# A change to a kernel

A Trainium2 kernel in Tile for eight cores. Each change is traced through the code before it is run; then its result is given, and at the end why.

## The kernel

This version passes the check below. Lines that stand in the diff are not repeated here, as marked.

~~~python
from concourse import mybir
from concourse.masks import make_identity
from concourse.libnrt import (
    PhysicalAddress,
    get_dma_mask_from_physical,
    logical_to_physical_core_id,
)
BF = mybir.dt.bfloat16
F32 = mybir.dt.float32
ALU = mybir.AluOpType
ACT = mybir.ActivationFunctionType
P = 128
NC = 8
D = 256
LN_EPS = 1e-5
SHARD = ("core_a", "core_b", "hbm")
def input_shard_spec():
    return {"x": (SHARD, None, None), "adj": (SHARD, None, None)}
def kernel(tc, ins, outs):
    nc = tc.nc
    out = outs[0]
    x, adj = ins["x"], ins["adj"]
    with (
        tc.sbuf_pool(name="sb", bufs=1) as sb,
        tc.sbuf_pool(name="wk", bufs=3) as wk,
        tc.psum_pool(name="ps", bufs=1) as ps,
        nc.allow_low_precision("bf16 matmul operands"),
        nc.allow_non_contiguous_dma("bias columns"),
    ):
        def mmtile(name):
            return ps.tile([P, 512], F32, name=name, tag="mm", bufs=4)
        def mmtile_bf(name):
# ... lines 33 to 344 stand in the diff
                def phys(rank, arm=arm, r=r):
                    return logical_to_physical_core_id(arm.logical - r + rank, arm.node_id_4, trn_type="TRN2")
                root = phys(0)
                if r == 0:
                    cc.wait_entry_barrier(synchronizes=[l[:] for l in land])
                    inc = sum(bin(get_dma_mask_from_physical(phys(s), root)).count("1") for s in range(1, 8))
                    for c in range(NC):
                        nc.gpsimd.dma_start(out=out[0, c * P:(c + 1) * P, :], in_=outc[c][:])
                        cc.wait_inc(cc.sems[c], inc, acquire=[land[c][:]])
                        nc.gpsimd.dma_start(out=out[1:8, c * P:(c + 1) * P, :].rearrange("r p d -> p r d"), in_=land[c][:, 1:8, :])
                else:
                    pa = PhysicalAddress.from_phys(root, node_id=arm.node_id_4)
                    mask = get_dma_mask_from_physical(arm.pa.phys, root)
                    for c in range(NC):
                        cc.remote_dma(land[c][:, r, :], outc[c][:], remote_sem=cc.sems[c], pid=pa.pnc, routing_id=pa.rid, dma_engine_mask=mask)
~~~

## The check

Each version is built for the chip and then run in the instruction-level simulator with its race detector on. The run must end, and the outputs must be finite and agree with the reference within bounds. A version can fail by a data race, a semaphore race, a deadlock, NaN or inf, wrong values, a read of memory that it has not written, or a refusal by the build. The simulator fills memory that was never written with NaN and refuses most reads of bytes that still belong to an earlier tile. Tile gives a tile its slot at its first write; tiles of one tag take their slots in the order in which the code first writes them, while other ready work may be reordered; a deadlock over slots is found when the kernel is built.

## Change 1, to the kernel above

~~~diff
--- before.py
+++ after.py
@@ -33,312 +33,474 @@
             return ps.tile([P, 1024], BF, name=name, tag="mm", bufs=4)
         def acctile(name, w=512):
             return ps.tile([P, w], F32, name=name, tag="acc", bufs=4)
+        V, S, G, T, SY = nc.vector, nc.scalar, nc.gpsimd, nc.tensor, nc.sync
+        S.preload_act_table_set("natural_log_exp_and_others")
+        order = tc.manual_schedule()
+        order.__enter__()
         xin = sb.tile([P, NC, D], BF, name="xin")
         xr = x[0].rearrange("(c p) d -> p c d", p=P)
-        for g in range(2):
-            nc.sync.dma_start(out=xin[:, 4 * g:4 * g + 4, :], in_=xr[:, 4 * g:4 * g + 4, :])
         wq = sb.tile([P, 2, 257], BF, name="wq")
         wkk = sb.tile([P, 2, D], BF, name="wkk")
         bkc = sb.tile([P, 2], BF, name="bkc")
-        nc.scalar.dma_start(out=wq[:, :, 0:256], in_=ins["L0_gnn_Wq_w"][:].rearrange("(o p) d -> p o d", p=P))
-        nc.scalar.dma_start(out=wkk[:], in_=ins["L0_gnn_Wk_w"][:].rearrange("(o p) d -> p o d", p=P))
+        adjn = [sb.tile([P, 1024], BF, name=f"adjn{c}") for c in range(NC)]
+        wv = sb.tile([P, 2, D], BF, name="wv")
+        bvb = sb.tile([P, D], BF, name="bvb")
+        SY.dma_start(out=xin[:, 0:4, :], in_=xr[:, 0:4, :])
+        S.dma_start(out=wq[:, :, 0:256], in_=ins["L0_gnn_Wq_w"][:].rearrange("(o p) d -> p o d", p=P))
+        S.dma_start(out=wkk[:], in_=ins["L0_gnn_Wk_w"][:].rearrange("(o p) d -> p o d", p=P))
+        SY.dma_start(out=xin[:, 4:8, :], in_=xr[:, 4:8, :])
+        for c in range(4):
+            SY.dma_start(out=adjn[c][:], in_=adj[0, c * P:(c + 1) * P, :])
+        SY.dma_start(out=wv[:], in_=ins["L0_gnn_Wv_w"][:].rearrange("(o p) d -> p o d", p=P))
+        SY.dma_start(out=bvb[:], in_=ins["L0_gnn_Wv_b"][:].unsqueeze(0).to_broadcast([P, D]))
+        for c in range(4, NC):
+            SY.dma_start(out=adjn[c][:], in_=adj[0, c * P:(c + 1) * P, :])
         ident = sb.tile([P, P], BF, name="ident")
         make_identity(nc, ident[:])
-        nc.gpsimd.dma_start(out=wq[:, :, 256], in_=ins["L0_gnn_Wq_b"][:].rearrange("(o p) -> p o", p=P))
-        nc.gpsimd.dma_start(out=bkc[:], in_=ins["L0_gnn_Wk_b"][:].rearrange("(o p) -> p o", p=P))
-        adjn = [sb.tile([P, 1024], BF, name=f"adjn{c}") for c in range(NC)]
-        for c in range(NC):
-            nc.sync.dma_start(out=adjn[c][:], in_=adj[0, c * P:(c + 1) * P, :])
-        wv = sb.tile([P, 2, D], BF, name="wv")
-        nc.gpsimd.dma_start(out=wv[:], in_=ins["L0_gnn_Wv_w"][:].rearrange("(o p) d -> p o d", p=P))
-        bvb = sb.tile([P, D], BF, name="bvb")
-        nc.gpsimd.dma_start(out=bvb[:], in_=ins["L0_gnn_Wv_b"][:].unsqueeze(0).to_broadcast([P, D]))
+        G.dma_start(out=wq[:, :, 256], in_=ins["L0_gnn_Wq_b"][:].rearrange("(o p) -> p o", p=P))
+        G.dma_start(out=bkc[:], in_=ins["L0_gnn_Wk_b"][:].rearrange("(o p) -> p o", p=P))
         w1 = sb.tile([P, 2, D], BF, name="w1")
-        nc.gpsimd.dma_start(out=w1[:], in_=ins["L1_gnn_w"][:].rearrange("(f p) o -> p f o", p=P))
+        SY.dma_start(out=w1[:], in_=ins["L1_gnn_w"][:].rearrange("(f p) o -> p f o", p=P))
         w2 = sb.tile([P, 2, 512], BF, name="w2")
-        nc.gpsimd.dma_start(out=w2[:], in_=ins["L2_gnn_W"][:].rearrange("(o p) f -> p o f", p=P))
-        wv3 = sb.tile([P, 2, D], BF, name="wv3")
-        nc.gpsimd.dma_start(out=wv3[:], in_=ins["L3_gnn_Wv"][:].rearrange("(f p) o -> p f o", p=P))
-        awb = sb.tile([P, 512], BF, name="awb")
-        nc.gpsimd.dma_start(out=awb[:], in_=ins["L3_gnn_aw"][:, :].rearrange("a b -> b a").to_broadcast([P, 512]))
-        bv3b = sb.tile([P, D], BF, name="bv3b")
-        nc.gpsimd.dma_start(out=bv3b[:], in_=ins["L3_gnn_bv"][:].unsqueeze(0).to_broadcast([P, D]))
-        abb = sb.tile([P, 1], BF, name="abb")
-        nc.gpsimd.dma_start(out=abb[:], in_=ins["L3_gnn_ab"][:].unsqueeze(0).to_broadcast([P, 1]))
+        SY.dma_start(out=w2[:], in_=ins["L2_gnn_W"][:].rearrange("(o p) f -> p o f", p=P))
         wk3 = sb.tile([P, 3, 2, D], BF, name="wk3")
-        for k in range(3):
-            nc.gpsimd.dma_start(out=wk3[:, k], in_=ins["L3_gnn_Wk"][k].rearrange("(f p) o -> p f o", p=P))
-        bk3 = sb.tile([P, 3, D], BF, name="bk3")
-        for k in range(3):
-            nc.gpsimd.dma_start(out=bk3[:, k], in_=ins["L3_gnn_bk"][k:k + 1].to_broadcast([P, D]))
-        def ln_pair(xa, c0, h, tag):
+        SY.dma_start(out=wk3[:].rearrange("p k f o -> p (k f) o"), in_=ins["L3_gnn_Wk"][:].rearrange("k (f p) o -> p (k f) o", p=P))
+        epsc = sb.tile([P, 1], F32, name="epsc")
+        V.memset(epsc[:], LN_EPS)
+        ones = sb.tile([P, P], BF, name="ones")
+        V.memset(ones[:], 1.0)
+        vaug = sb.tile([P, NC, 257], BF, name="vaug")
+        V.memset(vaug[:, :, 256:257], 1.0)
+        g2 = sb.tile([P, NC, 257], BF, name="g2")
+        V.memset(g2[:, :, 256:257], 1.0)
+        def stats(xa, c0, tag):
             st = wk.tile([P, 2, 6], F32, name=f"st{tag}", tag="st")
             mv = wk.tile([P, 2, 2], F32, name=f"mv{tag}", tag="mv")
             for k in range(2):
-                nc.vector.bn_stats(out=st[:, k, :], in_=xa[:, c0 + k, :])
-                nc.vector.bn_aggr(out=mv[:, k, :], in_=st[:, k, :])
+                V.bn_stats(out=st[:, k, :], in_=xa[:, c0 + k, :])
+                V.bn_aggr(out=mv[:, k, :], in_=st[:, k, :])
             rstd = wk.tile([P, 2], F32, name=f"rstd{tag}", tag="rstd")
-            lnv = wk.tile([P, 2], F32, name=f"lnv{tag}", tag="lnv")
-            nc.scalar.activation(out=lnv[:], in_=mv[:, :, 1], func=ACT.Ln, bias=epsc[:], scale=1.0)
-            nc.scalar.activation(out=rstd[:], in_=lnv[:], func=ACT.Exp, scale=-0.5)
+            G.tensor_scalar(out=rstd[:], in0=mv[:, :, 1], scalar1=LN_EPS, scalar2=-0.5, op0=ALU.add, op1=ALU.pow)
+            return mv, rstd
+        def norm(xa, c0, h, tag):
+            mv, rstd = stats(xa, c0, tag)
             nmr = wk.tile([P, 2], F32, name=f"nmr{tag}", tag="nmr")
-            nc.vector.scalar_tensor_tensor(out=nmr[:], in0=mv[:, :, 0], scalar=-1.0, in1=rstd[:], op0=ALU.mult, op1=ALU.mult)
-            for k in range(2):
-                nc.scalar.activation(out=h[:, c0 + k, :], in_=xa[:, c0 + k, :], func=ACT.Relu, bias=nmr[:, k:k + 1], scale=rstd[:, k:k + 1])
-        epsc = sb.tile([P, 1], F32, name="epsc")
-        nc.vector.memset(epsc[:], LN_EPS)
+            G.scalar_tensor_tensor(out=nmr[:], in0=mv[:, :, 0], scalar=-1.0, in1=rstd[:], op0=ALU.mult, op1=ALU.mult)
+            for k in range(2):
+                S.activation(out=h[:, c0 + k, :], in_=xa[:, c0 + k, :], func=ACT.Relu, bias=nmr[:, k:k + 1], scale=rstd[:, k:k + 1])
         h0 = sb.tile([P, NC, D], BF, name="h0", tag="h", bufs=2)
-        for g in range(4):
-            ln_pair(xin, 2 * g, h0, f"a{g}")
-        def transpose_half(h, hT, half, ev):
-            pt = mmtile_bf(f"pt{half}")
+        h0T = sb.tile([P, 2, 1024], BF, name="h0T", tag="hT", bufs=2)
+        def norm0(c0):
+            mv, rstd = stats(xin, c0, f"a{c0}")
+            return lambda: [V.tensor_scalar(out=h0[:, c0 + k, :], in0=xin[:, c0 + k, :], scalar1=mv[:, k, 0:1], scalar2=rstd[:, k:k + 1], op0=ALU.subtract, op1=ALU.mult) for k in range(2)]
+        def tr(h, c0, n, name):
+            pt = mmtile_bf(name)
             for d in range(2):
+                for k in range(n):
+                    T.transpose(out=pt[:, (d * n + k) * P:(d * n + k + 1) * P], in_=h[:, c0 + k, d * P:(d + 1) * P], identity=ident[:])
+            return pt[:, 0:2 * n * P].rearrange("p (d n) -> p d n", d=2)
+        mt = sb.tile([P, 2, D], BF, name="mt")
+        qk = sb.tile([P, 2], BF, name="qk")
+        wvt = sb.tile([P, 2, D], BF, name="wvt")
+        kb = sb.tile([P, 2], F32, name="kb")
+        kpT = sb.tile([P, 2, 1024], BF, name="kpT")
+        tk = sb.tile([P, NC], F32, name="tk")
+        x0b = sb.tile([P, NC, D], F32, name="x0b", tag="xa")
+        x1 = sb.tile([P, NC, D], F32, name="x1", tag="xb")
+        h1 = sb.tile([P, NC, D], BF, name="h1", tag="h", bufs=2)
+        adjT = [[sb.tile([P, 2, 512], BF, name=f"adjT{half}_{q}") for q in range(4)] for half in range(2)]
+        def aT(mc, half):
+            return adjT[half][mc // 2][:, mc % 2, :]
+        def tr_adj(half, q, eng, acc=False):
+            pa = ps.tile([P, 1024], BF, name=f"pa{half}{q}", tag="acc", bufs=4) if acc else mmtile_bf(f"pa{half}{q}")
+            for m in range(2):
+                mc = 2 * q + m
                 for k in range(4):
-                    nc.tensor.transpose(out=pt[:, d * 512 + k * P:d * 512 + (k + 1) * P], in_=h[:, half * 4 + k, d * P:(d + 1) * P], identity=ident[:])
-            src = pt[:].rearrange("p (d n) -> p d n", d=2)
-            dst = hT[:, :, half * 512:(half + 1) * 512]
-            if ev == "v":
-                nc.vector.tensor_copy(out=dst, in_=src)
+                    T.transpose(out=pa[:, m * 512 + k * P:m * 512 + (k + 1) * P], in_=adjn[half * 4 + k][:, mc * P:(mc + 1) * P], identity=ident[:])
+            src = pa[:].rearrange("p (m n) -> p m n", m=2)
+            if eng == "v":
+                V.tensor_copy(out=adjT[half][q][:], in_=src)
             else:
-                nc.scalar.copy(out=dst, in_=src)
-        mt = sb.tile([P, 2, D], BF, name="mt")
-        wvt = sb.tile([P, 2, 257], BF, name="wvt")
-        kb = sb.tile([P, 2], F32, name="kb")
+                S.copy(out=adjT[half][q][:], in_=src)
+        def kprime(half, eng):
+            for i in range(2):
+                pkp = mmtile(f"pkp{half}{i}")
+                for d in range(2):
+                    T.matmul(pkp[:], lhsT=mt[:, d, i * P:(i + 1) * P], rhs=h0T[:, d, half * 512:(half + 1) * 512], start=(d == 0), stop=(d == 1))
+                dst = kpT[:, i, half * 512:(half + 1) * 512]
+                if eng[i] == "v":
+                    V.tensor_scalar(out=dst, in0=pkp[:], scalar1=kb[:, i:i + 1], scalar2=None, op0=ALU.add)
+                else:
+                    S.activation(out=dst, in_=pkp[:], func=ACT.Identity, bias=kb[:, i:i + 1], scale=1.0)
+        def keybias(half):
+            pq = mmtile(f"pq{half}")
+            for c in range(4):
+                for d in range(2):
+                    cc = half * 4 + c
+                    T.matmul(pq[:, c:c + 1], lhsT=h0T[:, d, cc * P:(cc + 1) * P], rhs=qk[:, d:d + 1], start=(d == 0), stop=(d == 1))
+            V.tensor_copy(out=tk[:, half * 4:half * 4 + 4], in_=pq[:, 0:4])
+        def values(pr, eng):
+            pv = mmtile(f"pv{pr}")
+            for k in range(2):
+                c = 2 * pr + k
+                for d in range(2):
+                    T.matmul(pv[:, k * 256:(k + 1) * 256], lhsT=h0T[:, d, c * P:(c + 1) * P], rhs=wvt[:, d, :], start=(d == 0), stop=(d == 1))
+            src = pv[:].rearrange("p (c d) -> p c d", c=2)
+            if eng == "v":
+                V.tensor_copy(out=vaug[:, 2 * pr:2 * pr + 2, 0:256], in_=src)
+            else:
+                S.copy(out=vaug[:, 2 * pr:2 * pr + 2, 0:256], in_=src)
+        wT = {}
+        po = {}
+        def score(half, k):
+            pst = mmtile(f"ps{half}{k}")
+            for d in range(2):
+                T.matmul(pst[:], lhsT=kpT[:, d, k * P:(k + 1) * P], rhs=h0T[:, d, half * 512:(half + 1) * 512], start=(d == 0), stop=(d == 1))
+            ex = wk.tile([P, 512], BF, name=f"ex{half}{k}", tag="ex")
+            S.activation(out=ex[:], in_=pst[:], func=ACT.Exp, bias=tk[:, k:k + 1], scale=1.0)
+            w = wk.tile([P, 512], BF, name=f"w{half}{k}", tag="w", bufs=6)
+            V.tensor_tensor(out=w[:], in0=ex[:], in1=aT(k, half), op=ALU.mult)
+            wT[half, k] = w
+        def pv_mm(half, i, k):
+            if (half, i) not in po:
+                po[half, i] = acctile(f"po{half}{i}", 257)
+            T.matmul(po[half, i][:], lhsT=wT[half, k][:, i * P:(i + 1) * P], rhs=vaug[:, k, :], start=(k == 0), stop=(k == NC - 1))
+        def pv(half, k):
+            for i in range(4):
+                pv_mm(half, i, k)
+        def epi0(half, i):
+            c = half * 4 + i
+            rs = wk.tile([P, 1], F32, name=f"rs{c}", tag="rs")
+            V.reciprocal(out=rs[:], in_=po[half, i][:, 256:257])
+            V.scalar_tensor_tensor(out=x1[:, c, :], in0=po[half, i][:, 0:256], scalar=rs[:], in1=x0b[:, c, :], op0=ALU.mult, op1=ALU.add)
+        n0, n2 = norm0(0), norm0(2)
         for i in range(2):
             pm = mmtile(f"pm{i}")
             for o in range(2):
-                nc.tensor.matmul(pm[:, 0:257], lhsT=wkk[:, o, i * P:(i + 1) * P], rhs=wq[:, o, :], start=(o == 0), stop=(o == 1))
-            nc.vector.tensor_copy(out=mt[:, i, :], in_=pm[:, 0:256])
-            nc.vector.tensor_copy(out=wvt[:, i, 256:257], in_=pm[:, 256:257])
+                T.matmul(pm[:, 0:257], lhsT=wkk[:, o, i * P:(i + 1) * P], rhs=wq[:, o, :], start=(o == 0), stop=(o == 1))
+            S.copy(out=mt[:, i, :], in_=pm[:, 0:256])
+            S.copy(out=qk[:, i:i + 1], in_=pm[:, 256:257])
         pk = mmtile("pk")
         for i in range(2):
             for o in range(2):
-                nc.tensor.matmul(pk[:, i:i + 1], lhsT=wq[:, o, i * P:(i + 1) * P], rhs=bkc[:, o:o + 1], start=(o == 0), stop=(o == 1))
-        nc.vector.tensor_copy(out=kb[:], in_=pk[:, 0:2])
-        h0T = sb.tile([P, 2, 1024], BF, name="h0T", tag="hT", bufs=2)
-        transpose_half(h0, h0T, 0, "v")
-        transpose_half(h0, h0T, 1, "v")
-        kpT = sb.tile([P, 2, 1024], BF, name="kpT")
-        for half in range(2):
-            for i in range(2):
-                pkp = mmtile(f"pkp{half}{i}")
-                for d in range(2):
-                    nc.tensor.matmul(pkp[:], lhsT=mt[:, d, i * P:(i + 1) * P], rhs=h0T[:, d, half * 512:(half + 1) * 512], start=(d == 0), stop=(d == 1))
-                nc.scalar.activation(out=kpT[:, i, half * 512:(half + 1) * 512], in_=pkp[:], func=ACT.Identity, bias=kb[:, i:i + 1], scale=1.0)
+                T.matmul(pk[:, i:i + 1], lhsT=wq[:, o, i * P:(i + 1) * P], rhs=bkc[:, o:o + 1], start=(o == 0), stop=(o == 1))
+        S.copy(out=kb[:], in_=pk[:, 0:2])
+        n0()
+        n2()
+        def h0_tr(half):
+            src = tr(h0, 4 * half, 4, f"pt{half}")
+            V.tensor_scalar(out=h0T[:, 0, half * 512:(half + 1) * 512], in0=src[:, 0, :], scalar1=0.0, scalar2=None, op0=ALU.max)
+            S.activation(out=h0T[:, 1, half * 512:(half + 1) * 512], in_=src[:, 1, :], func=ACT.Relu)
+        h0_tr(0)
+        kprime(0, "vs")
+        keybias(0)
         pvw = mmtile_bf("pvw")
         for o in range(2):
             for d in range(2):
-                nc.tensor.transpose(out=pvw[:, d * 256 + o * P:d * 256 + (o + 1) * P], in_=wv[:, o, d * P:(d + 1) * P], identity=ident[:])
-        nc.vector.tensor_copy(out=wvt[:, :, 0:256], in_=pvw[:, 0:512].rearrange("p (d o) -> p d o", d=2))
-        adjT = [[sb.tile([P, 2, 512], BF, name=f"adjT{half}_{q}") for q in range(4)] for half in range(2)]
-        def aT(mc, half):
-            return adjT[half][mc // 2][:, mc % 2, :]
-        def adj_transpose(half):
-            for q in range(4):
-                pa = mmtile_bf(f"pa{half}{q}")
-                for mm in range(2):
-                    mc = 2 * q + mm
-                    for k in range(4):
-                        nc.tensor.transpose(out=pa[:, mm * 512 + k * P:mm * 512 + (k + 1) * P], in_=adjn[half * 4 + k][:, mc * P:(mc + 1) * P], identity=ident[:])
-                if q % 2:
-                    nc.scalar.copy(out=adjT[half][q][:], in_=pa[:].rearrange("p (m n) -> p m n", m=2))
-                else:
-                    nc.vector.tensor_copy(out=adjT[half][q][:], in_=pa[:].rearrange("p (m n) -> p m n", m=2))
-        adj_transpose(0)
-        vaug = sb.tile([P, NC, 257], BF, name="vaug")
-        nc.vector.memset(vaug[:, :, 256:257], 1.0)
-        tk = sb.tile([P, NC], F32, name="tk")
+                T.transpose(out=pvw[:, d * 256 + o * P:d * 256 + (o + 1) * P], in_=wv[:, o, d * P:(d + 1) * P], identity=ident[:])
+        tr_adj(0, 0, "v", acc=True)
+        score(0, 0)
+        S.copy(out=wvt[:], in_=pvw[:, 0:512].rearrange("p (d o) -> p d o", d=2))
+        n4, n6 = norm0(4), norm0(6)
+        n4()
+        n6()
+        score(0, 1)
+        tr_adj(0, 1, "v", acc=True)
+        values(0, "s")
+        h0_tr(1)
+        score(0, 2)
         for c in range(NC):
-            pv = mmtile(f"pv{c}")
-            for d in range(2):
-                nc.tensor.matmul(pv[:, 0:257], lhsT=h0T[:, d, c * P:(c + 1) * P], rhs=wvt[:, d, :], start=(d == 0), stop=(d == 1))
-            nc.vector.tensor_copy(out=vaug[:, c, 0:256], in_=pv[:, 0:256])
-            nc.vector.tensor_copy(out=tk[:, c:c + 1], in_=pv[:, 256:257])
-        x0b = sb.tile([P, NC, D], F32, name="x0b", tag="xa")
-        for c in range(NC):
-            nc.gpsimd.tensor_tensor(out=x0b[:, c, :], in0=xin[:, c, :], in1=bvb[:], op=ALU.add)
-        deg = sb.tile([P, NC], F32, name="deg")
-        scr = sb.tile([P, 1024], BF, name="scr")
-        x1 = sb.tile([P, NC, D], F32, name="x1", tag="xb")
-        h1 = sb.tile([P, NC, D], BF, name="h1", tag="h", bufs=2)
-        adj_done = False
-        for half in range(2):
-            if half == 1:
-                adj_transpose(1)
-            po = [acctile(f"po{half}{i}", 257) for i in range(4)]
-            wT = []
-            for k in range(NC):
-                pst = mmtile(f"ps{half}{k}")
-                for d in range(2):
-                    nc.tensor.matmul(pst[:], lhsT=kpT[:, d, k * P:(k + 1) * P], rhs=h0T[:, d, half * 512:(half + 1) * 512], start=(d == 0), stop=(d == 1))
-                ex = wk.tile([P, 512], BF, name=f"ex{half}{k}", tag="ex")
-                nc.scalar.activation(out=ex[:], in_=pst[:], func=ACT.Exp, bias=tk[:, k:k + 1], scale=1.0)
-                w = wk.tile([P, 512], BF, name=f"w{half}{k}", tag="w", bufs=4)
-                nc.vector.tensor_tensor(out=w[:], in0=ex[:], in1=aT(k, half), op=ALU.mult)
-                wT.append(w)
-                for i in range(4):
-                    nc.tensor.matmul(po[i][:], lhsT=w[:, i * P:(i + 1) * P], rhs=vaug[:, k, :], start=(k == 0), stop=(k == NC - 1))
-            for i in range(4):
-                c = half * 4 + i
-                rs = wk.tile([P, 1], F32, name=f"rs{c}", tag="rs")
-                nc.vector.reciprocal(out=rs[:], in_=po[i][:, 256:257])
-                nc.vector.scalar_tensor_tensor(out=x1[:, c, :], in0=po[i][:, 0:256], scalar=rs[:], in1=x0b[:, c, :], op0=ALU.mult, op1=ALU.add)
-                if i % 2:
-                    ln_pair(x1, c - 1, h1, f"b{c}")
-        def agg_half_mm(acc, h, half, mcs):
+            G.tensor_tensor(out=x0b[:, c, :], in0=xin[:, c, :], in1=bvb[:], op=ALU.add)
+        kprime(1, "vs")
+        tr_adj(0, 2, "v", acc=True)
+        score(0, 3)
+        keybias(1)
+        values(1, "s")
+        tr_adj(0, 3, "v", acc=True)
+        pv(0, 0)
+        score(0, 4)
+        values(2, "v")
+        pv(0, 1)
+        score(0, 5)
+        pv(0, 2)
+        values(3, "v")
+        pv(0, 3)
+        score(0, 6)
+        pv(0, 4)
+        score(0, 7)
+        pv(0, 5)
+        tr_adj(1, 0, "v")
+        pv(0, 6)
+        score(1, 0)
+        pv(0, 7)
+        tr_adj(1, 1, "s")
+        score(1, 1)
+        epi0(0, 0)
+        epi0(0, 1)
+        score(1, 2)
+        epi0(0, 2)
+        epi0(0, 3)
+        pv(1, 0)
+        tr_adj(1, 2, "s")
+        score(1, 3)
+        pv(1, 1)
+        norm(x1, 0, h1, "b0")
+        score(1, 4)
+        pv(1, 2)
+        tr_adj(1, 3, "v")
+        score(1, 5)
+        pv(1, 3)
+        norm(x1, 2, h1, "b2")
+        score(1, 6)
+        pv(1, 4)
+        score(1, 7)
+        degb = sb.tile([P, 1024], F32, name="degb")
+        pdeg = {}
+        def deg_mm(half, mcs):
+            if half not in pdeg:
+                pdeg[half] = mmtile(f"pdeg{half}")
+            for mc in mcs:
+                T.matmul(pdeg[half][:], lhsT=ones[:], rhs=aT(mc, half), start=(mc == 0), stop=(mc == NC - 1))
+        def deg_ev(half):
+            sl = degb[:, half * 512:(half + 1) * 512]
+            V.tensor_scalar(out=sl, in0=pdeg[half][:], scalar1=1e-6, scalar2=None, op0=ALU.max)
+            V.reciprocal(out=sl, in_=sl)
+        deg_mm(0, range(0, 4))
+        for i in range(4):
+            for k in range(5, NC):
+                pv_mm(1, i, k)
+            if i < 2:
+                epi0(1, i)
+        norm(x1, 4, h1, "b4")
+        for i in range(2, 4):
+            epi0(1, i)
+        norm(x1, 6, h1, "b6")
+        def agg(acc, h, half, mcs):
             for mc in mcs:
                 for f in range(2):
-                    nc.tensor.matmul(acc[half][f][:], lhsT=h[:, mc, f * P:(f + 1) * P], rhs=aT(mc, half), start=(mc == 0), stop=(mc == NC - 1))
-        for c in range(NC):
-            nc.scalar.activation(out=scr[:], in_=adjn[c][:], func=ACT.Copy, accum_out=deg[:, c:c + 1])
+                    T.matmul(acc[half][f][:], lhsT=h[:, mc, f * P:(f + 1) * P], rhs=aT(mc, half), start=(mc == 0), stop=(mc == NC - 1))
         x2 = sb.tile([P, NC, D], F32, name="x2", tag="xa")
         h2 = sb.tile([P, NC, D], BF, name="h2", tag="h", bufs=2)
         acc = [[acctile(f"ag1{half}{f}") for f in range(2)] for half in range(2)]
-        agg_half_mm(acc, h1, 0, range(0, 4))
-        agg_half_mm(acc, h1, 1, range(0, 4))
-        agg_half_mm(acc, h1, 0, range(4, 8))
-        agg_half_mm(acc, h1, 1, range(4, 8))
-        for half in range(2):
+        ags = {}
+        def ev1(half):
             ag = wk.tile([P, 2, 512], BF, name=f"ag1s{half}", tag="ag", bufs=2)
-            nc.scalar.copy(out=ag[:, 0, :], in_=acc[half][0][:])
-            nc.vector.tensor_copy(out=ag[:, 1, :], in_=acc[half][1][:])
-            for pr in range(2):
-                pw = mmtile(f"pw1{half}{pr}")
-                for k in range(2):
-                    for f in range(2):
-                        nc.tensor.matmul(pw[:, k * 256:(k + 1) * 256], lhsT=ag[:, f, (2 * pr + k) * P:(2 * pr + k + 1) * P], rhs=w1[:, f, :], start=(f == 0), stop=(f == 1))
-                c0 = half * 4 + pr * 2
-                nc.vector.tensor_tensor(out=x2[:, c0:c0 + 2, :], in0=pw[:].rearrange("p (c d) -> p c d", c=2), in1=x1[:, c0:c0 + 2, :], op=ALU.add)
-                ln_pair(x2, c0, h2, f"c{c0}")
-        rdeg = sb.tile([P, NC], F32, name="rdeg")
-        nc.vector.tensor_scalar(out=rdeg[:], in0=deg[:], scalar1=1e-6, scalar2=None, op0=ALU.max)
-        nc.vector.reciprocal(out=rdeg[:], in_=rdeg[:])
-        ones = sb.tile([P, P], BF, name="ones")
-        nc.vector.memset(ones[:], 1.0)
-        rdb = sb.tile([P, 1024], F32, name="rdb")
-        for half in range(2):
-            prd = mmtile(f"prd{half}")
-            for k in range(4):
-                dg = wk.tile([P, P], BF, name=f"dg{half}{k}", tag="dg")
-                c = half * 4 + k
-                nc.vector.tensor_scalar(out=dg[:], in0=ident[:], scalar1=rdeg[:, c:c + 1], scalar2=None, op0=ALU.mult)
-                nc.tensor.matmul(prd[:, k * P:(k + 1) * P], lhsT=ones[:], rhs=dg[:], start=True, stop=True)
-            nc.vector.tensor_copy(out=rdb[:, half * 512:(half + 1) * 512], in_=prd[:])
+            S.copy(out=ag[:, 0, :], in_=acc[half][0][:])
+            V.tensor_copy(out=ag[:, 1, :], in_=acc[half][1][:])
+            ags[half] = ag
+        def out1(half, pr):
+            ag = ags[half]
+            pw = mmtile(f"pw1{half}{pr}")
+            for k in range(2):
+                for f in range(2):
+                    T.matmul(pw[:, k * 256:(k + 1) * 256], lhsT=ag[:, f, (2 * pr + k) * P:(2 * pr + k + 1) * P], rhs=w1[:, f, :], start=(f == 0), stop=(f == 1))
+            c0 = half * 4 + pr * 2
+            V.tensor_tensor(out=x2[:, c0:c0 + 2, :], in0=pw[:].rearrange("p (c d) -> p c d", c=2), in1=x1[:, c0:c0 + 2, :], op=ALU.add)
+            norm(x2, c0, h2, f"c{c0}")
+        agg(acc, h1, 0, range(0, 4))
+        deg_mm(0, range(4, 8))
+        deg_ev(0)
+        agg(acc, h1, 1, range(0, 4))
+        u = sb.tile([P, 2, 2], F32, name="u")
+        uscr = sb.tile([P, D], F32, name="uscr")
+        ub = sb.tile([P, 2], F32, name="ub")
+        ubs = sb.tile([P, 3], F32, name="ubs")
+        usm = sb.tile([P, 2, 4], BF, name="usm")
+        u2b = sb.tile([P, 2, P], BF, name="u2b")
+        bks = sb.tile([P, D], F32, name="bks")
+        wv3 = sb.tile([P, 2, D], BF, name="wv3")
+        awb = sb.tile([P, 512], BF, name="awb")
+        bv3b = sb.tile([P, D], BF, name="bv3b")
+        abb = sb.tile([P, 1], BF, name="abb")
+        bk3 = sb.tile([P, 3, D], BF, name="bk3")
+        G.dma_start(out=wv3[:], in_=ins["L3_gnn_Wv"][:].rearrange("(f p) o -> p f o", p=P))
+        G.dma_start(out=awb[:], in_=ins["L3_gnn_aw"][:, :].rearrange("a b -> b a").to_broadcast([P, 512]))
+        G.dma_start(out=bv3b[:], in_=ins["L3_gnn_bv"][:].unsqueeze(0).to_broadcast([P, D]))
+        G.dma_start(out=abb[:], in_=ins["L3_gnn_ab"][:].unsqueeze(0).to_broadcast([P, 1]))
+        for k in range(3):
+            G.dma_start(out=bk3[:, k], in_=ins["L3_gnn_bk"][k:k + 1].to_broadcast([P, D]))
+        G.tensor_tensor(out=bks[:], in0=bk3[:, 0, :], in1=bk3[:, 1, :], op=ALU.add)
+        G.tensor_tensor(out=bks[:], in0=bks[:], in1=bk3[:, 2, :], op=ALU.add)
+        def uprod():
+            for f in range(2):
+                for a in range(2):
+                    V.scalar_tensor_tensor(out=uscr[:], in0=wv3[:, f, :], scalar=1.0, in1=awb[:, a * 256:(a + 1) * 256], op0=ALU.mult, op1=ALU.mult, accum_out=u[:, f, a:a + 1])
+            for a in range(2):
+                V.scalar_tensor_tensor(out=uscr[:], in0=bv3b[:], scalar=1.0, in1=awb[:, a * 256:(a + 1) * 256], op0=ALU.mult, op1=ALU.mult, accum_out=ub[:, a:a + 1])
+            V.tensor_tensor(out=ub[:, 1:2], in0=ub[:, 1:2], in1=abb[:], op=ALU.add)
+            V.tensor_scalar(out=ubs[:, 0:1], in0=ub[:, 0:1], scalar1=0.2, scalar2=None, op0=ALU.mult)
+            V.tensor_scalar(out=ubs[:, 1:2], in0=ub[:, 1:2], scalar1=0.8, scalar2=None, op0=ALU.mult)
+            V.tensor_scalar(out=ubs[:, 2:3], in0=ub[:, 1:2], scalar1=-0.2, scalar2=-27.631021, op0=ALU.mult, op1=ALU.add)
+            for f in range(2):
+                V.tensor_copy(out=usm[:, f, 0:2], in_=u[:, f, :])
+                V.tensor_tensor(out=usm[:, f, 2:4], in0=u[:, f, :], in1=usm[:, f, 0:2], op=ALU.subtract)
+                V.tensor_scalar(out=u2b[:, f, :], in0=ones[:], scalar1=u[:, f, 1:2], scalar2=None, op0=ALU.mult)
+        uprod()
+        agg(acc, h1, 0, range(4, 8))
+        ev1(0)
+        agg(acc, h1, 1, range(4, 6))
+        out1(0, 0)
+        out1(0, 1)
+        agg(acc, h1, 1, range(6, 8))
+        ev1(1)
+        deg_mm(1, range(0, 8))
+        out1(1, 0)
+        deg_ev(1)
+        out1(1, 1)
         w2t = sb.tile([P, 4, D], BF, name="w2t")
         pw2 = mmtile_bf("pw2")
         for f in range(4):
             for o in range(2):
-                nc.tensor.transpose(out=pw2[:, f * 256 + o * P:f * 256 + (o + 1) * P], in_=w2[:, o, f * P:(f + 1) * P], identity=ident[:])
-        nc.vector.tensor_copy(out=w2t[:], in_=pw2[:].rearrange("p (f o) -> p f o", f=4))
+                T.transpose(out=pw2[:, f * 256 + o * P:f * 256 + (o + 1) * P], in_=w2[:, o, f * P:(f + 1) * P], identity=ident[:])
+        S.copy(out=w2t[:], in_=pw2[:].rearrange("p (f o) -> p f o", f=4))
         x3 = sb.tile([P, NC, D], F32, name="x3", tag="xb")
         h3 = sb.tile([P, NC, D], BF, name="h3", tag="h", bufs=2)
         h2T = sb.tile([P, 2, 1024], BF, name="h2T", tag="hT", bufs=2)
         acc = [[acctile(f"ag2{half}{f}") for f in range(2)] for half in range(2)]
-        agg_half_mm(acc, h2, 0, range(0, 4))
-        agg_half_mm(acc, h2, 1, range(0, 4))
-        transpose_half(h2, h2T, 0, "s")
-        agg_half_mm(acc, h2, 0, range(4, 8))
-        agg_half_mm(acc, h2, 1, range(4, 8))
-        transpose_half(h2, h2T, 1, "s")
-        for half in range(2):
+        pw = {}
+        def ev2(half):
             ag = wk.tile([P, 2, 512], BF, name=f"ag2s{half}", tag="ag", bufs=2)
             for f in range(2):
-                nc.vector.tensor_tensor(out=ag[:, f, :], in0=acc[half][f][:], in1=rdb[:, half * 512:(half + 1) * 512], op=ALU.mult)
-            for pr in range(2):
-                pw = mmtile(f"pw2{half}{pr}")
-                for k in range(2):
-                    cc = half * 4 + pr * 2 + k
-                    sl = pw[:, k * 256:(k + 1) * 256]
-                    for f in range(2):
-                        nc.tensor.matmul(sl, lhsT=h2T[:, f, cc * P:(cc + 1) * P], rhs=w2t[:, f, :], start=(f == 0), stop=False)
-                    for f in range(2):
-                        nc.tensor.matmul(sl, lhsT=ag[:, f, (2 * pr + k) * P:(2 * pr + k + 1) * P], rhs=w2t[:, 2 + f, :], start=False, stop=(f == 1))
-                c0 = half * 4 + pr * 2
-                nc.vector.scalar_tensor_tensor(out=x3[:, c0:c0 + 2, :], in0=pw[:].rearrange("p (c d) -> p c d", c=2), scalar=0.0, in1=x2[:, c0:c0 + 2, :], op0=ALU.max, op1=ALU.add)
-                ln_pair(x3, c0, h3, f"d{c0}")
-        u = sb.tile([P, 2, 2], F32, name="u")
-        uscr = sb.tile([P, D], F32, name="uscr")
-        for f in range(2):
-            for a in range(2):
-                nc.vector.scalar_tensor_tensor(out=uscr[:], in0=wv3[:, f, :], scalar=1.0, in1=awb[:, a * 256:(a + 1) * 256], op0=ALU.mult, op1=ALU.mult, accum_out=u[:, f, a:a + 1])
-        ub = sb.tile([P, 2], F32, name="ub")
-        for a in range(2):
-            nc.vector.scalar_tensor_tensor(out=uscr[:], in0=bv3b[:], scalar=1.0, in1=awb[:, a * 256:(a + 1) * 256], op0=ALU.mult, op1=ALU.mult, accum_out=ub[:, a:a + 1])
-        nc.vector.tensor_tensor(out=ub[:, 1:2], in0=ub[:, 1:2], in1=abb[:], op=ALU.add)
-        ubs = sb.tile([P, 3], F32, name="ubs")
-        nc.vector.tensor_scalar(out=ubs[:, 0:1], in0=ub[:, 0:1], scalar1=0.2, scalar2=None, op0=ALU.mult)
-        nc.vector.tensor_scalar(out=ubs[:, 1:2], in0=ub[:, 1:2], scalar1=0.8, scalar2=None, op0=ALU.mult)
-        nc.vector.tensor_scalar(out=ubs[:, 2:3], in0=ub[:, 1:2], scalar1=-0.2, scalar2=-27.631021, op0=ALU.mult, op1=ALU.add)
-        usm = sb.tile([P, 2, 4], BF, name="usm")
-        u2b = sb.tile([P, 2, P], BF, name="u2b")
-        for f in range(2):
-            nc.vector.tensor_copy(out=usm[:, f, 0:2], in_=u[:, f, :])
-            nc.vector.tensor_tensor(out=usm[:, f, 2:4], in0=u[:, f, :], in1=usm[:, f, 0:2], op=ALU.subtract)
-            nc.vector.tensor_scalar(out=u2b[:, f, :], in0=ones[:], scalar1=u[:, f, 1:2], scalar2=None, op0=ALU.mult)
-        bks = sb.tile([P, D], F32, name="bks")
-        nc.gpsimd.tensor_tensor(out=bks[:], in0=bk3[:, 0, :], in1=bk3[:, 1, :], op=ALU.add)
-        nc.gpsimd.tensor_tensor(out=bks[:], in0=bks[:], in1=bk3[:, 2, :], op=ALU.add)
+                V.tensor_tensor(out=ag[:, f, :], in0=acc[half][f][:], in1=degb[:, half * 512:(half + 1) * 512], op=ALU.mult)
+            ags[half] = ag
+        def self2(p):
+            pw[p] = mmtile(f"pw2{p}")
+            for k in range(2):
+                cc = 2 * p + k
+                for f in range(2):
+                    T.matmul(pw[p][:, k * 256:(k + 1) * 256], lhsT=h2T[:, f, cc * P:(cc + 1) * P], rhs=w2t[:, f, :], start=(k == 0 and f == 0), stop=False, skip_group_check=True)
+        def out2(p):
+            for k in range(2):
+                i = 2 * (p % 2) + k
+                for f in range(2):
+                    T.matmul(pw[p][:, k * 256:(k + 1) * 256], lhsT=ags[p // 2][:, f, i * P:(i + 1) * P], rhs=w2t[:, 2 + f, :], start=False, stop=(f == 1), skip_group_check=True)
+            c0 = 2 * p
+            V.scalar_tensor_tensor(out=x3[:, c0:c0 + 2, :], in0=pw[p][:].rearrange("p (c d) -> p c d", c=2), scalar=0.0, in1=x2[:, c0:c0 + 2, :], op0=ALU.max, op1=ALU.add)
+            norm(x3, c0, h3, f"d{c0}")
+        def h2_tr(half):
+            src = tr(h2, 4 * half, 4, f"ph2{half}")
+            S.copy(out=h2T[:, :, half * 512:(half + 1) * 512], in_=src)
+        for p in range(2):
+            agg(acc, h2, 0, range(2 * p, 2 * p + 2))
+            agg(acc, h2, 1, range(2 * p, 2 * p + 2))
+        h2_tr(0)
+        agg(acc, h2, 0, range(4, 8))
+        ev2(0)
+        agg(acc, h2, 1, range(4, 6))
+        h2_tr(1)
+        self2(0)
+        self2(1)
+        agg(acc, h2, 1, range(6, 8))
+        ev2(1)
+        out2(0)
+        out2(1)
+        self2(2)
+        self2(3)
+        out2(2)
+        out2(3)
         h3T = sb.tile([P, 2, 1024], BF, name="h3T", tag="hT", bufs=2)
         gB = sb.tile([P, 1024], BF, name="gB")
-        psc = ps.tile([P, NC, 4], F32, name="psc", tag="mm", bufs=4)
-        for half in range(2):
-            transpose_half(h3, h3T, half, "v")
-            pg = mmtile(f"pg{half}")
-            for f in range(2):
-                nc.tensor.matmul(pg[:], lhsT=u2b[:, f, :], rhs=h3T[:, f, half * 512:(half + 1) * 512], start=(f == 0), stop=(f == 1))
-            nc.scalar.activation(out=gB[:, half * 512:(half + 1) * 512], in_=pg[:], func=ACT.Exp, bias=ubs[:, 1:2], scale=0.8)
-        for c in range(NC):
-            for f in range(2):
-                nc.tensor.matmul(psc[:, c, :], lhsT=h3T[:, f, c * P:(c + 1) * P], rhs=usm[:, f, :], start=(f == 0), stop=(f == 1))
         scs = sb.tile([P, NC, 2], F32, name="scs")
         sct = sb.tile([P, NC, 4], F32, name="sct")
-        nc.vector.tensor_copy(out=sct[:], in_=psc[:])
-        nc.vector.tensor_tensor(out=scs[:], in0=sct[:, :, 0:2], in1=sct[:, :, 2:4], op=ALU.add)
         e1 = sb.tile([P, NC], F32, name="e1")
         e2 = sb.tile([P, NC], F32, name="e2")
         epi = sb.tile([P, NC], F32, name="epi")
-        nc.scalar.activation(out=e1[:], in_=scs[:, :, 0], func=ACT.Exp, bias=ub[:, 0:1], scale=1.0)
-        nc.scalar.activation(out=e2[:], in_=scs[:, :, 0], func=ACT.Exp, bias=ubs[:, 0:1], scale=0.2)
-        nc.scalar.activation(out=epi[:], in_=scs[:, :, 1], func=ACT.Exp, bias=ubs[:, 2:3], scale=-0.2)
-        alT = [[sb.tile([P, 512], BF, name=f"al{half}_{j}") for j in range(NC)] for half in range(2)]
-        for half in range(2):
-            for j in range(NC):
-                t = wk.tile([P, 512], BF, name=f"t{half}{j}", tag="ex")
-                nc.vector.tensor_scalar(out=t[:], in0=gB[:, half * 512:(half + 1) * 512], scalar1=e1[:, j:j + 1], scalar2=e2[:, j:j + 1], op0=ALU.mult, op1=ALU.max)
-                nc.vector.tensor_tensor(out=alT[half][j][:], in0=t[:], in1=aT(j, half), op=ALU.mult)
-        g2 = sb.tile([P, NC, 257], BF, name="g2")
-        nc.vector.memset(g2[:, :, 256:257], 1.0)
         z1 = sb.tile([P, NC, D], F32, name="z1", tag="xa")
-        for c in range(NC):
-            pz = mmtile(f"pz{c}")
-            for k in range(2):
-                for f in range(2):
-                    nc.tensor.matmul(pz[:, k * 256:(k + 1) * 256], lhsT=h3T[:, f, c * P:(c + 1) * P], rhs=wk3[:, 2 - k, f, :], start=(f == 0), stop=(f == 1))
-            nc.scalar.copy(out=g2[:, c, 0:256], in_=pz[:, 0:256])
-            nc.scalar.copy(out=z1[:, c, :], in_=pz[:, 256:512])
         rsx = sb.tile([P, NC], F32, name="rsx")
         y = sb.tile([P, NC, D], BF, name="y")
-        for c in range(NC):
-            pt1 = acctile(f"pt1{c}", 257)
-            for j in range(NC):
-                nc.tensor.matmul(pt1[:], lhsT=alT[c // 4][j][:, (c % 4) * P:(c % 4 + 1) * P], rhs=g2[:, j, :], start=(j == 0), stop=(j == NC - 1))
-            nc.vector.tensor_tensor(out=rsx[:, c:c + 1], in0=pt1[:, 256:257], in1=epi[:, c:c + 1], op=ALU.add)
-            nc.vector.reciprocal(out=rsx[:, c:c + 1], in_=rsx[:, c:c + 1])
-            nc.vector.scalar_tensor_tensor(out=y[:, c, :], in0=pt1[:, 0:256], scalar=rsx[:, c:c + 1], in1=z1[:, c, :], op0=ALU.mult, op1=ALU.add)
+        alT = [[sb.tile([P, 512], BF, name=f"al{half}_{j}") for j in range(NC)] for half in range(2)]
+        def h3_tr(p):
+            src = tr(h3, 2 * p, 2, f"ph3{p}")
+            V.tensor_copy(out=h3T[:, :, p * 256:(p + 1) * 256], in_=src)
+        def rowfac(half):
+            pg = mmtile(f"pg{half}")
+            for f in range(2):
+                T.matmul(pg[:], lhsT=u2b[:, f, :], rhs=h3T[:, f, half * 512:(half + 1) * 512], start=(f == 0), stop=(f == 1))
+            S.activation(out=gB[:, half * 512:(half + 1) * 512], in_=pg[:], func=ACT.Exp, bias=ubs[:, 1:2], scale=0.8)
+        def colfac(half):
+            psc = ps.tile([P, 4, 4], F32, name=f"psc{half}", tag="mm", bufs=4)
+            sl = slice(half * 4, half * 4 + 4)
+            for c in range(4):
+                for f in range(2):
+                    cc = half * 4 + c
+                    T.matmul(psc[:, c, :], lhsT=h3T[:, f, cc * P:(cc + 1) * P], rhs=usm[:, f, :], start=(f == 0), stop=(f == 1))
+            V.tensor_copy(out=sct[:, sl, :], in_=psc[:])
+            V.tensor_tensor(out=scs[:, sl, :], in0=sct[:, sl, 0:2], in1=sct[:, sl, 2:4], op=ALU.add)
+            S.activation(out=e1[:, sl], in_=scs[:, sl, 0], func=ACT.Exp, bias=ub[:, 0:1], scale=1.0)
+            S.activation(out=e2[:, sl], in_=scs[:, sl, 0], func=ACT.Exp, bias=ubs[:, 0:1], scale=0.2)
+            S.activation(out=epi[:, sl], in_=scs[:, sl, 1], func=ACT.Exp, bias=ubs[:, 2:3], scale=-0.2)
+        def alpha(half, j):
+            t = wk.tile([P, 512], BF, name=f"t{half}{j}", tag="ex")
+            V.tensor_scalar(out=t[:], in0=gB[:, half * 512:(half + 1) * 512], scalar1=e1[:, j:j + 1], scalar2=e2[:, j:j + 1], op0=ALU.mult, op1=ALU.max)
+            V.tensor_tensor(out=alT[half][j][:], in0=t[:], in1=aT(j, half), op=ALU.mult)
+        def zprod(c):
+            pz = mmtile(f"pz{c}")
+            for k in range(2):
+                for f in range(2):
+                    T.matmul(pz[:, k * 256:(k + 1) * 256], lhsT=h3T[:, f, c * P:(c + 1) * P], rhs=wk3[:, 2 - k, f, :], start=(f == 0), stop=(f == 1))
+            S.copy(out=g2[:, c, 0:256], in_=pz[:, 0:256])
+            S.copy(out=z1[:, c, :], in_=pz[:, 256:512])
+        pt1 = {}
+        def hop1(c, js):
+            if c not in pt1:
+                pt1[c] = acctile(f"pt1{c}", 257)
+            for j in js:
+                T.matmul(pt1[c][:], lhsT=alT[c // 4][j][:, (c % 4) * P:(c % 4 + 1) * P], rhs=g2[:, j, :], start=(j == 0), stop=(j == NC - 1))
+        def yrow(c):
+            V.tensor_tensor(out=rsx[:, c:c + 1], in0=pt1[c][:, 256:257], in1=epi[:, c:c + 1], op=ALU.add)
+            V.reciprocal(out=rsx[:, c:c + 1], in_=rsx[:, c:c + 1])
+            V.scalar_tensor_tensor(out=y[:, c, :], in0=pt1[c][:, 0:256], scalar=rsx[:, c:c + 1], in1=z1[:, c, :], op0=ALU.mult, op1=ALU.add)
+        h3_tr(0)
+        h3_tr(1)
+        colfac(0)
+        rowfac(0)
+        zprod(0)
+        zprod(1)
+        for j in range(4):
+            alpha(0, j)
+        zprod(2)
+        h3_tr(2)
+        zprod(3)
+        h3_tr(3)
+        colfac(1)
+        rowfac(1)
+        for j in range(4, 8):
+            alpha(0, j)
+        for j in range(4):
+            zprod(4 + j)
+            for c in range(4):
+                hop1(c, [j])
+        for j in range(4, 8):
+            for c in range(4):
+                hop1(c, [j])
+        for j in range(8):
+            alpha(1, j)
+            if j >= 4:
+                yrow(j - 4)
+        for c in range(4, 8):
+            hop1(c, range(8))
+            yrow(c)
         outc = [sb.tile([P, D], BF, name=f"outc{c}") for c in range(NC)]
         land = [sb.tile([P, 8, D], BF, name=f"land{c}") for c in range(NC)]
-        for c in range(NC):
+        z0 = {}
+        def zlast(c):
             pz = mmtile(f"pzz{c}")
             for f in range(2):
-                nc.tensor.matmul(pz[:, 0:256], lhsT=h3T[:, f, c * P:(c + 1) * P], rhs=wk3[:, 0, f, :], start=(f == 0), stop=(f == 1))
-            z0 = wk.tile([P, D], F32, name=f"z0{c}", tag="z0")
-            nc.vector.tensor_tensor(out=z0[:], in0=pz[:, 0:256], in1=bks[:], op=ALU.add)
+                T.matmul(pz[:, 0:256], lhsT=h3T[:, f, c * P:(c + 1) * P], rhs=wk3[:, 0, f, :], start=(f == 0), stop=(f == 1))
+            z0[c] = wk.tile([P, D], F32, name=f"z0{c}", tag="z0")
+            V.tensor_tensor(out=z0[c][:], in0=pz[:, 0:256], in1=bks[:], op=ALU.add)
+        zlast(0)
+        zlast(1)
+        for c in range(NC):
             pt2 = acctile(f"pt2{c}", 256)
             for j in range(NC):
-                nc.tensor.matmul(pt2[:], lhsT=alT[c // 4][j][:, (c % 4) * P:(c % 4 + 1) * P], rhs=y[:, j, :], start=(j == 0), stop=(j == NC - 1))
+                T.matmul(pt2[:], lhsT=alT[c // 4][j][:, (c % 4) * P:(c % 4 + 1) * P], rhs=y[:, j, :], start=(j == 0), stop=(j == NC - 1))
+            if c + 2 < NC:
+                zlast(c + 2)
             hh = wk.tile([P, D], F32, name=f"hh{c}", tag="hh")
-            nc.vector.scalar_tensor_tensor(out=hh[:], in0=pt2[:], scalar=rsx[:, c:c + 1], in1=z0[:], op0=ALU.mult, op1=ALU.add)
-            nc.vector.scalar_tensor_tensor(out=outc[c][:], in0=hh[:], scalar=0.0, in1=x3[:, c, :], op0=ALU.max, op1=ALU.add)
+            V.scalar_tensor_tensor(out=hh[:], in0=pt2[:], scalar=rsx[:, c:c + 1], in1=z0[c][:], op0=ALU.mult, op1=ALU.add)
+            V.scalar_tensor_tensor(out=outc[c][:], in0=hh[:], scalar=0.0, in1=x3[:, c, :], op0=ALU.max, op1=ALU.add)
+        order.__exit__(None, None, None)
         with tc.collective(replica_groups=[list(range(8))], shared_outs=[l[:] for l in land], sems=NC) as cc:
             for arm in tc.SwitchCoreId([mybir.EngineType.Pool]):
                 r = arm.logical % 8
~~~

### Trace

1. The diff, in order.
- Engine aliases, `S.preload_act_table_set(...)`, `order = tc.manual_schedule()` entered by hand.
- Loads reordered: `wv`, `bvb`, `w1`, `w2`, `wk3` move from gpsimd to sync; `wk3` becomes one DMA; `adjn` is split 4+4.
- `ln_pair` becomes `stats`/`norm`, with rstd and nmr on gpsimd; `norm0` leaves out the relu, which moves to the evacuation in `h0_tr`.
- Layer 0 becomes helpers (`tr_adj`, `kprime`, `keybias`, `values`, `score`, `pv`, `epi0`) in a hand interleave. Tag "w" goes from 4 to 6 bufs, and "acc" also takes `pa` tiles.
- Degree: `ones` matmul into `pdeg`, then `degb`; `scr`, `deg`, `rdb`, `dg` go.
- Layers 1 to 3 are split into `agg`, `ev1/ev2`, `self2/out2`, `alpha`, `hop1`, `zlast`, with group flags changed in `self2`.
- `order.__exit__` precedes the collective.

2. Loads. Do all bytes arrive under the names read? `wq[:, :, 0:256]` comes from scalar and `wq[:, :, 256]` from gpsimd, covering 257 columns. `wk3` is viewed `p (k f) o`: source steps are 256·256 for k and 128·256 for f, so k is exactly twice f and the merge holds. Destination partitions stay in dim 0. Could a load moved to HWDGE need a cast, which the Trainium skill reserves for gpsimd DMAs? `x`, `adj`, `wq` and `wkk` already used sync or scalar into BF tiles; the DRAM dtype of `wv`, `bvb`, `w1`, `w2`, `wk3` is not printed. This remains a small residual risk.

3. gpsimd operands. `G.tensor_scalar(... op0=ALU.add, op1=ALU.pow)` reads `mv` and writes `rstd`; `G.scalar_tensor_tensor` reads `mv` and `rstd`. All are SBUF tiles from `wk`, so the no-PSUM rule is kept. (var+eps)^-0.5 equals the removed exp(-0.5·ln). The Trainium skill does not say whether Pool accepts pow or `scalar_tensor_tensor`; this too is residual. Each core reads its own partitions when nmr follows rstd.

4. Relu move. `h0` is now signed. Who reads it? Only `tr(h0, ...)`. `h0_tr` applies `op0=ALU.max` with 0.0 to d=0 and Relu to d=1. With n=4 the d=0 columns are 0:512 and d=1 columns 512:1024, matching `rearrange("p (d n) ...")`. Both halves of `pt` lie in one 2 KiB bank and are read by VectorE and ScalarE: a collision if simultaneous. They belong to one tile, and Tile serializes same-bank accesses by two engines within a tensor. No unordered pair results.

5. "mm" slots, 4 banks. First-write order starts pm0, pm1, pk, pt0, pkp00, pkp01, pq0, pvw, ps00. Tile 5 needs pm0, whose two S copies are already written. Is `pvw` held too long? After it come ps00, then the `wvt` copy, then ps01, pv0, pt1; pvw's slot is free again after the copy. S meets the exp of ps00 before that copy, and ps00 takes pkp00's slot, already drained, so no cycle. Middle: `pdeg0` stays open from `deg_mm(0, range(0,4))` to `deg_ev(0)`, and only `agg` on "acc" lies between. `pdeg1` is overlapped by one `pw1`. Later: pw11 (half 1, pr 1), pw2, ph20, ph21, pw20, pw21, pw22, pw23; pw22 needs ph20's copy, written long before. Every release precedes its reuse in code order.

6. "acc" slots. pa00..pa03 each drain at once by VectorE. po00..po03 start at `pv(0,0)` after `tr_adj(0,3)`. po10..po13 start at `pv(1,0)`, after all four `epi0(0,i)`. ag1 follows all `epi0(1,i)`; ag2 follows `ev1(0)` and `ev1(1)`; pt10..pt13 follow `ev2(1)`. `hop1(4)` needs `yrow(0)`, written at j=4 of the alpha loop. Last: pt20 follows `yrow(4)`. "mm" plus "acc" is 8 banks.

7. "w" with 6 slots. Scores 0 to 5 fill six; score(0,6) needs w00, released by `pv(0,0)`. score(1,2) is the 11th and needs w04, read by `pv(0,4)`. score(1,6) is the 15th and needs w10, read by `pv(1,0)`. score(1,7) needs w11, read by `pv(1,1)`. The tail then reads k=5,6,7, completing 0..7 with stop at 7.

8. Are scores early for their operands? score(0,0) uses `tk[:, 0:1]` (`keybias(0)`), `kpT` columns 0:128 (`kprime(0)`) and `adjT[0][0]`. score(0,2) follows `tr_adj(0,1)`. score(0,4) needs `kprime(1)`, `keybias(1)` and `tr_adj(0,2)`, all before it. score(1,2), (1,4) and (1,6) follow `tr_adj(1,1)`, `(1,2)` and `(1,3)`. `pv(0,6)` needs `values(3)`, written before `pv(0,3)`. Column 256 of `vaug` is memset first.

9. `keybias` uses `qk` in place of column 256 of `wvt`; `pm[:, 256:257]` for chunk i goes to `qk[:, i]`, and the product over d gives the same scalar per row. `wvt` narrows to 256 with `values` reading exactly that.

10. Degree. out[p,n] is the sum over mc and partitions of aT, that is the row sum of adj at n, broadcast over p. `deg_ev` clamps at 1e-6 and inverts; `ev2` multiplies. Same number as the old `rdb`, without bf16 rounding of the diagonal.

11. `self2` flags. Only k=0, f=0 has `start`. The Trainium skill says a first matmul clears bits over the whole bank and quadrants, and a later one overwrites where the bit is clear. Trip k=0, f=0 clears and writes columns 0:256; f=1 adds; k=1, f=0 finds 256:512 clear and overwrites; f=1 adds. `out2` then adds both slices. `pw[0]` and `pw[1]` are in different banks, so the second start harms nothing. In `values` the second start comes after the first slice is finished; data stays.

12. Single-buffer tags. `x2` over `x0b`: the last read is `epi0(1,3)`. `x3` over `x1`: the last read is `out1(1,1)`. `z1` over `x2`: the last read is `out2(3)`, before `zprod(0)`. `h3` takes `h1`'s slot after its last agg; `h3T` takes `h0T`'s after score(1,7). `norm0(6)` needs the fourth mv/rstd, and n0() has already read the first.

13. Layer 3. `zprod(4+j)` follows `h3_tr(3)`; `alpha(0,4..7)` follows `colfac(1)`; `hop1(c,[j])` reads `g2[:, j]` from `zprod(j)`, j=0 early and j=7 in the last zprod trip. z0 has 3 slots: at c=0 `zlast(2)` fills the third, at c=1 `zlast(3)` needs z0[0], read at c=0. At c=5 `zlast(7)` needs z0[4], read at c=4.

14. `uprod` waits for gpsimd loads into fresh tiles, which wait for nothing on VectorE. `acc` is rebound only after `ev1(1)`. The collective is unchanged and reads `outc` after its VectorE writes. `scr` and `dg` gone roughly pay for two more 1 KiB "w" slots.

15. Weighing: no printed line leaves a read unwritten, a slot cycle or a broken group. The riskiest access is `pt` read by two engines in `h0_tr`, closed by per-tensor bank ordering. What remains is Pool legality of pow and `scalar_tensor_tensor`, and the dtype of moved loads. The forecast is a pass.

Verdict before the run: it passes the check (chance of passing: 80 in 100).

### Result

The version was refused by the build.

~~~text
AssertionError: tensor_scalar on nc.gpsimd: op0=add and op1=pow must each be one of bypass, add, subtract, mult, max, min, is_equal, is_gt, is_ge, is_le, is_lt, the Pool engine's TENSOR_SCALAR op set (neuron-cc: NCC_IXCG966 "Instruction engine check failed (Pool)"; a bit-vector op pair is a Vector-engine-only form there, NCC_IBIR766). not_equal and the bit-vector ops run on nc.vector.tensor_scalar; divide, pow, mod and abs_max on neither engine's tensor_scalar
~~~

## Trying a fix

The message refuses `op0=add and op1=pow` on `nc.gpsimd`. The only printed Pool call with that pair is the `rstd` line in `stats`, which the change put in place of Ln and Exp; step 3 left Pool's acceptance of pow open. The message also rules pow out on VectorE's `tensor_scalar`, so moving the line there is no cure. The repair has to supply (var + 1e-5)^-0.5 otherwise: ScalarE can take Ln with `bias=epsc[:]`, then Exp with scale -0.5, in place in `rstd`; `epsc` is still filled and the preloaded set holds both functions. The `nmr` line puts `scalar_tensor_tensor` on Pool too. The message does not judge it, so as a precaution it becomes a multiply by -1.0, an operation on the listed set, and a `tensor_tensor` multiply, both still on Pool.

~~~diff
--- before.py
+++ after.py
@@ -81,10 +81,12 @@
                 V.bn_aggr(out=mv[:, k, :], in_=st[:, k, :])
             rstd = wk.tile([P, 2], F32, name=f"rstd{tag}", tag="rstd")
-            G.tensor_scalar(out=rstd[:], in0=mv[:, :, 1], scalar1=LN_EPS, scalar2=-0.5, op0=ALU.add, op1=ALU.pow)
+            S.activation(out=rstd[:], in_=mv[:, :, 1], func=ACT.Ln, bias=epsc[:], scale=1.0)
+            S.activation(out=rstd[:], in_=rstd[:], func=ACT.Exp, scale=-0.5)
             return mv, rstd
         def norm(xa, c0, h, tag):
             mv, rstd = stats(xa, c0, tag)
             nmr = wk.tile([P, 2], F32, name=f"nmr{tag}", tag="nmr")
-            G.scalar_tensor_tensor(out=nmr[:], in0=mv[:, :, 0], scalar=-1.0, in1=rstd[:], op0=ALU.mult, op1=ALU.mult)
+            G.tensor_scalar(out=nmr[:], in0=mv[:, :, 0], scalar1=-1.0, scalar2=None, op0=ALU.mult)
+            G.tensor_tensor(out=nmr[:], in0=nmr[:], in1=rstd[:], op=ALU.mult)
             for k in range(2):
                 S.activation(out=h[:, c0 + k, :], in_=xa[:, c0 + k, :], func=ACT.Relu, bias=nmr[:, k:k + 1], scale=rstd[:, k:k + 1])
~~~

No pow is left, and Ln and Exp gave the same factor in the passing kernel. In-place use adds no tile. On ScalarE each pair follows its `bn_aggr` in code order; the fourth `rstd`, from `norm0(6)`, comes after `n0()` has released the first of three slots, so no cycle appears. The remaining risk is what the build refusal hid: the flags in `self2`, the dtypes of moved loads, or slot order. A pass is likelier than not. Chance of passing: 80 in 100.

The patched version passed the check.

The run confirms that the version builds, agrees with the reference and shows no race or deadlock in the simulator; it was not run on a chip. The patch cures the fault for the check, since no `pow` is left. It gives up the move of `rstd` from ScalarE to Pool, while `nmr` stays on Pool as two instructions. The edit of the `nmr` line was not run alone, so whether Pool refuses `scalar_tensor_tensor` remains open.

## Why change 1 failed

The deciding rule comes from the message: each of the two ops of a Pool `tensor_scalar` must be in Pool's own op set, and this is asserted while the kernel is being built. By the code's order the first such call is likely in `stats(xin, 0, "a0")`, reached through `norm0(0)`; the message does not name the call. Before the change, the two `nc.scalar.activation` calls in `ln_pair` with `ACT.Ln` and `ACT.Exp` gave the same value without a power op.

On a chip. The build refuses this version, so no program exists and nothing reaches a chip.

The trace in hindsight. Step 3 went wrong. It quoted the op pair, checked memory, arithmetic and core order, and then left the legality of the op as "residual". Step 15 named that residue yet still forecast a pass. The printed code carried signs: `pow` appears nowhere in the removed lines, the former kernel used Ln and Exp to get this value, and its only printed Pool arithmetic was `tensor_tensor` with add. A new op on a new engine deserved more weight than the slots and banks.

Step 3's doubt about `G.scalar_tensor_tensor` is still open, because the patched version no longer has that call. Step 14's remark on space holds: `scr` alone was 2 KiB a partition, the size of the two added "w" slots. Its clause that the loads `uprod` reads wait for nothing on VectorE is too strong: in the code's order those Pool loads stand behind the Pool instructions of `norm`, which read the `mv` that VectorE writes. Those writes come before `uprod`, so no cycle follows. Step 5's clause that only `agg` lies between the two uses of `pdeg0` leaves out the `pv_mm` tail and `epi0(1, i)`; these too use "acc", so its conclusion about the "mm" slots stands. Step 2's doubt about casts on the moved loads closes: the patched version keeps those DMAs and passes.

To carry over. When a change moves arithmetic to `nc.gpsimd.tensor_scalar`, check each of `op0` and `op1` against Pool's op set, and treat `pow` as refused there and, by the message, in VectorE's `tensor_scalar` too.
